# A change to a kernel

A Trainium2 kernel in Tile for eight cores. Each change is traced through the code before it is run; then its result is given, and at the end why.

## The inputs

From the reference program:

~~~python
kernel_name = 'mk_seq_postln_d2_jaxref_r8_9a316b'
~~~

The reference program's inputs, by name, type and shape, before any split over the cores:

~~~text
L0_attn_x: bfloat16 [16, 256, 128]
L0_attn_q_w: bfloat16 [16, 64, 128]
L0_attn_q_b: bfloat16 [16, 1, 64]
L0_attn_k_w: bfloat16 [16, 64, 128]
L0_attn_k_b: bfloat16 [16, 1, 64]
L0_attn_v_w: bfloat16 [16, 64, 128]
L0_attn_v_b: bfloat16 [16, 1, 64]
L0_attn_l_w: bfloat16 [128, 1024]
L0_attn_l_b: bfloat16 [1, 128]
L0_ffn_gate_w: bfloat16 [64, 128]
L0_ffn_gate_bias: bfloat16 [64]
L0_ffn_Wg: bfloat16 [64, 88, 128]
L0_ffn_Wu: bfloat16 [64, 88, 128]
L0_ffn_Wd: bfloat16 [64, 128, 88]
L0_ffn_Sg: bfloat16 [176, 128]
L0_ffn_Su: bfloat16 [176, 128]
L0_ffn_Sd: bfloat16 [128, 176]
L1_attn_wq: bfloat16 [128, 128]
L1_attn_bq: bfloat16 [128]
L1_attn_wk: bfloat16 [128, 128]
L1_attn_bk: bfloat16 [128]
L1_attn_wv: bfloat16 [128, 128]
L1_attn_bv: bfloat16 [128]
L1_attn_wo: bfloat16 [128, 128]
L1_attn_bo: bfloat16 [128]
L1_attn_rot_cos: bfloat16 [512, 4]
L1_attn_rot_sin: bfloat16 [512, 4]
L1_ffn_CB: bfloat16 [128, 128]
L1_ffn_SCB: bfloat16 [128]
L1_ffn_bias: bfloat16 [128]
~~~

## The kernel

This version passes the check below.

~~~python
import contextlib
import numpy as np
import ml_dtypes
import concourse.bass as bass
from concourse import mybir
BF = mybir.dt.bfloat16
F32 = mybir.dt.float32
AF = mybir.ActivationFunctionType
OP = mybir.AluOpType
AX = mybir.AxisListType
def input_shard_spec():
    return {"L0_attn_x": (("core_a", "core_b", "hbm"), None, None)}
def _consts():
    ident = np.eye(128, dtype=np.float32)
    sel = np.zeros((128, 4, 128), np.float32)
    for eg in range(4):
        for p in range(128):
            sel[eg * 16 + p // 8, eg, p] = 1.0
    p = np.arange(128)
    kmask = np.zeros((128, 64), np.float32)
    kmask[:] = (((p % 32) // 8)[:, None] == (np.arange(64) // 16)[None, :])
    vmask = np.zeros((128, 32), np.float32)
    vmask[:] = (((p % 64) // 16)[:, None] == (np.arange(32) // 8)[None, :])
    rep8 = (np.arange(128)[None, :] % 8 == p[:, None]).astype(np.float32)
    hsel = ((p % 32)[:, None] == ((p % 64) // 16)[None, :]).astype(np.float32)
    cen = np.eye(128, dtype=np.float32) - 1.0 / 128.0
    return np.concatenate([ident, sel.reshape(128, 512), kmask, vmask, rep8, cen, hsel], axis=1)
def kernel(tc, ins, outs):
    nc = tc.nc
    out = outs[0]
    PE, DVE, ACT, POOL, SP = nc.tensor, nc.vector, nc.scalar, nc.gpsimd, nc.sync
    cst_d = nc.inline_tensor(_consts().astype(ml_dtypes.bfloat16), name="cst_bf")
    id32_d = nc.inline_tensor(np.eye(128, dtype=np.float32), name="cst_id32")
    with (
        tc.sbuf_pool(name="w", bufs=1) as W,
        tc.sbuf_pool(name="work", bufs=2) as S,
        tc.psum_pool(name="ps", bufs=4) as PS,
        tc.psum_pool(name="pm", bufs=2) as PM,
        tc.psum_pool(name="pacc", bufs=2) as PA,
        contextlib.ExitStack() as stack,
        tc.manual_schedule(),
    ):
        def wt(shape, name, d=BF):
            return W.tile(shape, d, name=name)
        def mm(name="mm", d=F32):
            return PM.tile([128, 2048 // (4 if d == F32 else 2)], d, name=name, tag="mm")
        def sb(name="s"):
            return PS.tile([128, 512], F32, name=name, tag="s")
        x_d = ins["L0_attn_x"]
        xT = wt([128, 512], "xT")
        wkT = wt([128, 1024], "wkT")
        wqT = wt([128, 1024], "wqT")
        wvT = wt([128, 1024], "wvT")
        kb = wt([128, 8], "kb")
        vb = wt([128, 1024], "vb")
        cst = wt([128, 128 + 512 + 64 + 32 + 128 + 128 + 128], "cst")
        ident = cst[:, 0:128]
        sel = cst[:, 128:640].rearrange("p (g q) -> p g q", g=4)
        kmask = cst[:, 640:704]
        vmask = cst[:, 704:736]
        rep8 = cst[:, 736:864]
        cen = cst[:, 864:992]
        hsel = cst[:, 992:1120]
        id32 = wt([128, 128], "id32", F32)
        xtok = wt([128, 4, 128], "xtok")
        def hpd(k):
            return ins[k][:, :, :].rearrange("h p d -> (h p) d")
        def bload(eng, key, n, name, pool=None):
            t = (pool or wt)([128, n], name)
            eng.dma_start(out=t[:], in_=ins[key][:, :].flatten().partition_broadcast(128)
                          if len(ins[key].shape) == 2 else ins[key][:].partition_broadcast(128))
            return t
        wdn = [wt([128, 16, 88], f"wdn{g}") for g in range(4)]
        lwT = wt([128, 8, 128], "lwT")
        gwT = wt([128, 64], "gwT")
        sgT = wt([128, 176], "sgT")
        suT = wt([128, 176], "suT")
        wgT = [wt([128, 128, 11], f"wgT{g}") for g in range(4)]
        wuT = [wt([128, 128, 11], f"wuT{g}") for g in range(4)]
        sdn = wt([128, 176], "sdn")
        def load_wdn(g):
            SP.dma_start(out=wdn[g][:], in_=ins["L0_ffn_Wd"][g * 16:(g + 1) * 16].rearrange("e h i -> h e i"))
        idb = wt([128, 128], "idb")
        idle = wt([128, 512], "idle")
        DVE.memset(idle[:], 0.0)
        def keep_clock(t, n):
            for _ in range(n):
                PE.matmul(t[:], idle[:, 0:128], idle[:], start=True, stop=True)
        ACT.dma_start(
            out=xtok[:].rearrange("p (b i) d -> p b (i d)", b=2),
            in_=x_d[:, :, :].rearrange("b (p i) d -> p b (i d)", i=2))
        ACT.dma_start(out=idb[:], in_=cst_d[:, 0:128])
        POOL.dma_start(out=kb[:], in_=ins["L0_attn_k_b"][:, :, :].flatten().rearrange("(a q) -> q a", q=128))
        mhalf = wt([128, 2], "mhalf", F32)
        POOL.memset(mhalf[:], -0.5)
        SP.dma_start_transpose(wkT[:], hpd("L0_attn_k_w"))
        SP.dma_start_transpose(wqT[:], hpd("L0_attn_q_w"))
        SP.dma_start_transpose(wvT[:], hpd("L0_attn_v_w"))
        SP.dma_start(out=vb[:], in_=ins["L0_attn_v_b"][:, :, :].flatten().partition_broadcast(128))
        lb = bload(POOL, "L0_attn_l_b", 128, "lb")
        POOL.dma_start(out=id32[:], in_=id32_d[:, :])
        gb = bload(POOL, "L0_ffn_gate_bias", 64, "gb")
        SP.dma_start(out=cst[:], in_=cst_d[:, :])
        load_wdn(0)
        SP.dma_start_transpose(lwT[:], ins["L0_attn_l_w"][:, :])
        SP.dma_start_transpose(gwT[:], ins["L0_ffn_gate_w"][:, :])
        SP.dma_start_transpose(sgT[:], ins["L0_ffn_Sg"][:, :])
        SP.dma_start_transpose(suT[:], ins["L0_ffn_Su"][:, :])
        SP.dma_start(out=sdn[:], in_=ins["L0_ffn_Sd"][:, :])
        for g in range(4):
            SP.dma_start_transpose(wgT[g][:].rearrange("d p a -> d (p a)"),
                                   ins["L0_ffn_Wg"][g * 16:(g + 1) * 16].rearrange("e i d -> (e i) d"))
            SP.dma_start_transpose(wuT[g][:].rearrange("d p a -> d (p a)"),
                                   ins["L0_ffn_Wu"][g * 16:(g + 1) * 16].rearrange("e i d -> (e i) d"))
            if g < 3:
                load_wdn(g + 1)
        sq = {}
        for k in ("wk", "wq", "wv", "wo"):
            sq[k] = wt([128, 128], k + "T1")
            SP.dma_start_transpose(sq[k][:], ins["L1_attn_" + k][:, :])
        cbT0 = wt([128, 128], "cbT0")
        SP.dma_start_transpose(cbT0[:], ins["L1_ffn_CB"][:, :])
        keep_clock(sb("clk"), 9)
        for b in range(2):
            xp = mm("xp", BF)
            for i in range(2):
                PE.transpose(xp[:, i * 128:(i + 1) * 128], xtok[:, 2 * b + i, :], idb[:])
            DVE.tensor_copy(xT[:, b * 256:(b + 1) * 256].rearrange("d (p i) -> d i p", i=2),
                            xp[:, :256].rearrange("d (i p) -> d i p", i=2))
        keep_clock(sb("clk"), 2)
        gbh = wt([128, 64], "gbh", F32)
        POOL.tensor_scalar(gbh[:], gb[:], 0.5, None, op0=OP.add)
        xr = wt([128, 4, 128], "xr", F32)
        POOL.tensor_tensor(xr[:], xtok[:], lb[:].unsqueeze(1).to_broadcast([128, 4, 128]), op=OP.add)
        wdT = [wt([128, 11, 128], f"wdT{g}") for g in range(4)]
        sdT = wt([128, 2, 128], "sdT")
        def prep_wd(k):
            tp = mm("wdp", BF)
            if k == 6:
                for s in range(2):
                    PE.transpose(tp[:88, s * 128:(s + 1) * 128], sdn[:, s * 88:(s + 1) * 88], ident)
                DVE.tensor_copy(sdT[:88].rearrange("p s h -> p (s h)"), tp[:88, :256])
                return
            idx = list(range(k * 8, min(k * 8 + 8, 44)))
            for n, t in enumerate(idx):
                g, a = divmod(t, 11)
                PE.transpose(tp[:, n * 128:(n + 1) * 128],
                             wdn[g][:].rearrange("h e i -> h (e i)")[:, a:1408:11], ident)
            n0 = 0
            while n0 < len(idx):
                g, a = divmod(idx[n0], 11)
                n1 = n0
                while n1 < len(idx) and idx[n1] // 11 == g:
                    n1 += 1
                DVE.tensor_copy(wdT[g][:, a:a + n1 - n0, :],
                                tp[:, n0 * 128:n1 * 128].rearrange("p (a h) -> p a h", h=128))
                n0 = n1
        P1 = {}
        def load_l1():
            P1["scb"] = bload(SP, "L1_ffn_SCB", 128, "scb")
            P1["fb"] = bload(SP, "L1_ffn_bias", 128, "fb")
            P1["bocol"] = wt([128, 1], "bocol")
            SP.dma_start(out=P1["bocol"][:], in_=ins["L1_attn_bo"][:].unsqueeze(1))
            P1["won"] = wt([128, 128], "won")
            SP.dma_start(out=P1["won"][:], in_=ins["L1_attn_wo"][:, :])
            bvr = P1["bvr"] = wt([128, 64], "bvr")
            r8 = P1["r8"] = wt([8, 34], "r8")
            SP.dma_start(out=r8[:, 0:16], in_=ins["L1_attn_bq"][:].rearrange("(c d) -> d c", d=8))
            SP.dma_start(out=r8[:, 16:32], in_=ins["L1_attn_bk"][:].rearrange("(c d) -> d c", d=8))
            for two in range(2):
                SP.dma_start(out=r8[two:8:2, 32:33], in_=ins["L1_attn_rot_cos"][256].unsqueeze(1))
                SP.dma_start(out=r8[two:8:2, 33:34], in_=ins["L1_attn_rot_sin"][256].unsqueeze(1))
            for half in range(2):
                SP.dma_start(
                    out=bvr[half * 64:(half + 1) * 64, :].rearrange("p (j d) -> p j d", d=8),
                    in_=ins["L1_attn_bv"][:].rearrange("(j c d) -> c j d", c=2, d=8)[half].partition_broadcast(64))
            csd = P1["csd"] = wt([128, 8], "csd")
            SP.dma_start(out=csd[:, 0:4], in_=ins["L1_attn_rot_cos"][256].partition_broadcast(128))
            SP.dma_start(out=csd[:, 4:8], in_=ins["L1_attn_rot_sin"][256].partition_broadcast(128))
        load_l1()
        wks = wt([128, 16, 4, 8], "wks")
        wqs = wt([128, 16, 4, 8], "wqs")
        bks = wt([128, 16], "bks")
        kmf = wt([128, 4], "kmf", F32)
        cbT = wt([128, 128], "cbT")
        W2 = wt([128, 130], "W2")
        WO2 = wt([128, 130], "WO2")
        woc = wt([128, 128], "woc")
        fbc = wt([128, 128], "fbc", F32)
        ceps = wt([128, 1], "ceps", F32)
        eps = wt([128, 1], "eps", F32)
        POOL.memset(eps[:], 1e-5)
        r8s = wt([128, 34], "r8s", F32)
        bqr = r8s[:, 0:16]
        def prep_l1():
            sq2 = wt([128, 8], "sq2", F32)
            csd = P1["csd"]
            POOL.tensor_tensor(sq2[:], csd[:], csd[:], op=OP.mult)
            c2 = wt([128, 4], "c2", F32)
            POOL.tensor_tensor(c2[:], sq2[:, 0:4], sq2[:, 4:8], op=OP.add)
            kscale = wt([128, 4], "kscale", F32)
            POOL.tensor_scalar(kscale[:], c2[:], float(1.0 / np.sqrt(8.0)), None, op0=OP.mult)
            wk_sc = wt([128, 128], "wk_sc")
            POOL.tensor_tensor(
                wk_sc[:].rearrange("m (c k two) -> m c k two", c=16, two=2),
                sq["wk"][:].rearrange("m (c k two) -> m c k two", c=16, two=2),
                kscale[:].unsqueeze(1).unsqueeze(3).to_broadcast([128, 16, 4, 2]), op=OP.mult)
            POOL.tensor_copy(wks[:], wk_sc[:].rearrange("m (c d) -> m c d", d=8).unsqueeze(2).to_broadcast([128, 16, 4, 8]))
            POOL.tensor_copy(wqs[:], sq["wq"][:].rearrange("m (c d) -> m c d", d=8).unsqueeze(2).to_broadcast([128, 16, 4, 8]))
            r8p = mm("r8p")
            PE.matmul(r8p[:, :34], rep8[:8], P1["r8"][:], start=True, stop=True)
            DVE.tensor_copy(r8s[:], r8p[:, :34])
            cq2 = wt([128, 2], "cq2", F32)
            POOL.tensor_tensor(cq2[:], r8s[:, 32:34], r8s[:, 32:34], op=OP.mult)
            krow = wt([128, 1], "krow", F32)
            POOL.tensor_tensor(krow[:], cq2[:, 0:1], cq2[:, 1:2], op=OP.add)
            POOL.tensor_scalar(bks[:], r8s[:, 16:32], krow[:], float(1.0 / np.sqrt(8.0)), op0=OP.mult, op1=OP.mult)
            POOL.tensor_copy(kmf[:], kmask[:, 0:64:16])
            sc127 = wt([128, 128], "sc127", F32)
            POOL.tensor_scalar(sc127[:], P1["scb"][:], 1.0 / 127.0, None, op0=OP.mult)
            POOL.tensor_tensor(cbT[:], cbT0[:], sc127[:], op=OP.mult)
        def prep_fb():
            st = S.tile([128, 2, 6], F32, name="st")
            mv = S.tile([128, 2, 2], F32, name="mv")
            for k, t in enumerate((P1["fb"], sq["wo"])):
                DVE.bn_stats(st[:, k, :], t[:])
            for k in range(2):
                DVE.bn_aggr(mv[:, k, :], st[:, k, :])
            POOL.tensor_scalar(fbc[:], P1["fb"][:], mv[:, 0, 0:1], None, op0=OP.subtract)
            POOL.tensor_scalar(woc[:], sq["wo"][:], mv[:, 1, 0:1], None, op0=OP.subtract)
            POOL.tensor_scalar(ceps[:], mv[:, 0, 1:2], 1e-5, None, op0=OP.add)
        def cross(w):
            junk = S.tile([128, 128], BF, name="sqj")
            tot = S.tile([128, 1], F32, name="tot")
            DVE.scalar_tensor_tensor(junk[:], w[:, 0:128], 2.0 / 128.0, fbc[:], op0=OP.mult, op1=OP.mult,
                                     accum_out=tot[:])
            POOL.tensor_copy(w[:, 128:129], tot[:])
            POOL.tensor_tensor(w[:, 129:130], tot[:], w[:, 128:129], op=OP.subtract)
        def prep_w2(k):
            if k == 0:
                wp = mm("wp")
                PE.matmul(wp[:, :128], cen, cbT[:], start=True, stop=False)
                PE.matmul(wp[:, :128], cen, ident, start=False, stop=True)
                w2f = S.tile([128, 128], F32, name="w2f")
                rsum = S.tile([128, 1], F32, name="rsum")
                ACT.activation(w2f[:], wp[:, :128], AF.Copy, accum_out=rsum[:])
                mean = S.tile([128, 1], F32, name="mean")
                POOL.tensor_scalar(mean[:], rsum[:], 1.0 / 128.0, None, op0=OP.mult)
                POOL.tensor_scalar(W2[:, 0:128], w2f[:], mean[:], None, op0=OP.subtract)
            elif k == 1:
                cross(W2)
                wp2 = mm("wp2")
                PE.matmul(wp2[:, :128], P1["won"][:], W2[:, 0:128], start=True, stop=True)
                ACT.activation(WO2[:, 0:128], wp2[:, :128], AF.Copy)
            else:
                cross(WO2)
        def layernorm(zp, res, y, fill):
            z = S.tile([128, 2, 128], F32, name="z")
            DVE.tensor_tensor(z[:], zp, res, op=OP.add)
            st = S.tile([128, 2, 6], F32, name="st")
            mv = S.tile([128, 2, 2], F32, name="mv")
            for i in range(2):
                DVE.bn_stats(st[:, i, :], z[:, i, :])
            for i in range(2):
                DVE.bn_aggr(mv[:, i, :], st[:, i, :])
            ve = S.tile([128, 2], F32, name="ve")
            POOL.tensor_scalar(ve[:], mv[:, :, 1], 1e-5, None, op0=OP.add)
            rs = S.tile([128, 2], F32, name="rs")
            POOL.tensor_tensor(rs[:], ve[:], mhalf[:], op=OP.pow)
            fill()
            for i in range(2):
                DVE.tensor_scalar(y[:, i, :], z[:, i, :], mv[:, i, 0:1], rs[:, i:i + 1],
                                  op0=OP.subtract, op1=OP.mult)
        every = wt([128, 2, 8, 256], "every")
        mine = wt([128, 2, 256], "mine")
        ccs = []
        col = contextlib.ExitStack()
        def enter_collective():
            ccs.append(col.enter_context(
                tc.collective(replica_groups=[list(range(8))], shared_outs=[every[:]], sems=2)))
        DEN_LO, DEN_HI = 1.0e-15, 1.0e25
        N_OK = 128 * 576
        okc = wt([128, 3], "okc", F32)
        den0s = wt([128, 64], "den0s", F32)
        ones = wt([128, 1], "ones", F32)
        POOL.memset(ones[:], 1.0)
        total_i = wt([1, 1], "total_i", mybir.dt.int32)
        def in_range(k, v, lo, hi):
            n = v.shape[1]
            le = S.tile([128, n], BF, name=f"le{n}")
            both = S.tile([128, n], BF, name=f"both{n}")
            DVE.tensor_scalar(le[:], v, hi, None, op0=OP.is_le)
            return lambda: DVE.scalar_tensor_tensor(both[:], v, lo, le[:], op0=OP.is_ge, op1=OP.mult,
                                                    accum_out=okc[:, k:k + 1])
        def count_ok(cp):
            for k in range(3):
                PE.matmul(cp[:1, 0:1], ones[:], okc[:, k:k + 1], start=(k == 0), stop=(k == 2))
            return lambda: DVE.tensor_copy(total_i[:], cp[:1, 0:1])
        def forward(safe):
            def prep(f, *a):
                if not safe:
                    f(*a)
            l0 = contextlib.ExitStack()
            W0 = l0.enter_context(tc.sbuf_pool(name="l0", bufs=1))
            def w0(shape, name, d=BF):
                return W0.tile(shape, d, name=name)
            NEG, POS = -1.0e30, 1.0e30
            gsx = wt([128, 4, 12], "gsx", F32)
            POOL.memset(gsx[:], NEG)
            V = w0([128, 4, 1024], "V")
            qT = w0([128, 8, 512], "qT")
            kT = w0([128, 8, 512], "kT")
            den0 = wt([128, 2, 8, 2, 2], "den0", F32)
            rden0 = wt([128, 2, 8, 2, 2], "rden0", F32)
            ctxT = w0([128, 8, 512], "ctxT")
            x1 = wt([128, 4, 128], "x1", F32)
            x1T = wt([128, 512], "x1T")
            x1Tl = wt([128, 512], "x1Tl")
            def proj_qk(hp):
                kp = mm()
                PE.matmul(kp[:], wkT[:, hp * 128:(hp + 1) * 128], xT[:], start=True, stop=True)
                DVE.tensor_scalar(kT[:, hp, :], kp[:], kb[:, hp:hp + 1], None, op0=OP.add)
                qp = mm()
                PE.matmul(qp[:], wqT[:, hp * 128:(hp + 1) * 128], xT[:], start=True, stop=True)
                if hp % 2 == 0 or hp == 1:
                    ACT.activation(qT[:, hp, :], qp[:], AF.Copy)
                else:
                    DVE.tensor_copy(qT[:, hp, :], qp[:])
            def proj_v(tt, half):
                vp = mm()
                PE.matmul(vp[:], xT[:, tt * 128:(tt + 1) * 128], wvT[:, half * 512:(half + 1) * 512], start=True, stop=True)
                DVE.tensor_tensor(V[:, tt, half * 512:(half + 1) * 512], vp[:], vb[:, half * 512:(half + 1) * 512], op=OP.add)
            def scores(b, hp):
                E = W0.tile([128, 2, 2, 256], BF, name="E", bufs=6)
                sps = [sb("s0"), sb("s1")]
                for kt in range(2):
                    for hl in range(2):
                        r = slice(hl * 64, hl * 64 + 64)
                        c0 = b * 256 + kt * 128
                        PE.matmul(sps[hl][:, kt * 256:(kt + 1) * 256], kT[r, hp, c0:c0 + 128],
                                  qT[r, hp, b * 256:(b + 1) * 256], start=True, stop=True)
                if safe:
                    mx = W0.tile([128, 2, 2], F32, name="mx", bufs=2)
                    nmx = W0.tile([128, 2, 2], F32, name="nmx", bufs=2)
                    for hl in range(2):
                        DVE.tensor_reduce(mx[:, hl], sps[hl][:].rearrange("p (k q) -> p k q", k=2), axis=AX.X, op=OP.max)
                    DVE.tensor_scalar(nmx[:], mx[:], -0.125, None, op0=OP.mult)
                for hl in range(2):
                    for kt in range(2):
                        ACT.activation(E[:, hl, kt, :], sps[hl][:, kt * 256:(kt + 1) * 256], AF.Exp,
                                       bias=nmx[:, hl, kt:kt + 1] if safe else 0.0,
                                       scale=0.125, accum_out=den0[:, b, hp, kt, hl:hl + 1])
                return E
            cps = {}
            def scale_v(b, hp):
                DVE.reciprocal(rden0[:, b, hp], den0[:, b, hp])
                vs = W0.tile([128, 2, 2, 64], BF, name="vs", bufs=5)
                POOL.tensor_tensor(
                    vs[:], V[:, 2 * b:2 * b + 2, hp * 128:(hp + 1) * 128].rearrange("p k (h e) -> p k h e", h=2),
                    rden0[:, b, hp].unsqueeze(3).to_broadcast([128, 2, 2, 64]), op=OP.mult)
                return vs
            def ctx(b, hp, E, vs):
                if hp % 2 == 0:
                    cps[b] = PA.tile([128, 512], F32, name="cp", tag="acc")
                cp = cps[b]
                for kt in range(2):
                    for hl in range(2):
                        PE.matmul(cp[hl * 64:hl * 64 + 64, (hp % 2) * 256:(hp % 2) * 256 + 256], vs[:, kt, hl, :],
                                  E[:, hl, kt, :], start=(kt == 0), stop=(kt == 1))
                if hp % 2 == 1:
                    DVE.tensor_copy(ctxT[:, hp - 1:hp + 1, b * 256:(b + 1) * 256],
                                    cp[:].rearrange("p (h q) -> p h q", h=2))
            yps = {}
            def oproj(b, hps):
                if b not in yps:
                    yps[b] = mm("yp")
                for hp in hps:
                    for i in range(2):
                        PE.matmul(yps[b][:, i * 128:(i + 1) * 128], ctxT[:, hp, b * 256 + i:(b + 1) * 256:2], lwT[:, hp, :],
                                  start=(hp == 0 and i == 0), stop=(hp == 7 and i == 1))
            def ln1(b, fill):
                layernorm(yps[b][:, :256].rearrange("p (i d) -> p i d", i=2), xr[:, 2 * b:2 * b + 2, :],
                          x1[:, 2 * b:2 * b + 2, :], fill)
            def x1_t(b):
                tp = mm("tp")
                for i in range(2):
                    PE.transpose(tp[:, i * 128:(i + 1) * 128], x1[:, 2 * b + i, :], id32[:])
                cs = slice(b * 256, (b + 1) * 256)
                ACT.activation(x1T[:, cs], tp[:, :256], AF.Copy)
                DVE.tensor_tensor(x1Tl[:, cs], tp[:, :256], x1T[:, cs], op=OP.subtract)
            def half_tile(n, b):
                R, wg, wu, _ = weights(n)
                gu = sb("gu")
                cs = slice(b * 256, (b + 1) * 256)
                PE.matmul(gu[:R, 0:256], wg, x1T[:, cs], start=True, stop=True)
                PE.matmul(gu[:R, 256:512], wu, x1T[:, cs], start=True, stop=True)
                if b == 0:
                    live[n] = (S.tile([128, 512], BF, name="A0", bufs=HALF), S.tile([128, 512], BF, name="U0", bufs=HALF))
                A, U = live[n]
                ACT.activation(A[:R, cs], gu[:R, 0:256], AF.Silu)
                ACT.activation(U[:R, cs], gu[:R, 256:512], AF.Copy)
            tiles = [("s", s) for s in range(2)] + [(g, a) for g in range(4) for a in range(11)]
            NT, EARLY, HALF = len(tiles), 14, 8
            live = {}
            def weights(n):
                g, a = tiles[n]
                if g == "s":
                    return 88, sgT[:, a * 88:(a + 1) * 88], suT[:, a * 88:(a + 1) * 88], sdT[:88, a, :]
                return 128, wgT[g][:, :, a], wuT[g][:, :, a], wdT[g][:, a, :]
            steps = [(b, hp) for b in range(2) for hp in range(8)]
            extra = {1: [lambda: proj_v(0, 0), lambda: proj_v(1, 0)],
                     3: [lambda: proj_v(0, 1)], 4: [lambda: proj_v(1, 1)], 6: [lambda: prep(prep_wd, 0)],
                     7: [lambda: proj_v(2, 0), lambda: proj_v(3, 0)], 8: [lambda: prep(prep_wd, 1)],
                     9: [lambda: proj_v(2, 1), lambda: prep(prep_wd, 2)], 10: [lambda: proj_v(3, 1)], 11: [lambda: prep(prep_wd, 4)],
                     12: [lambda: oproj(0, range(8)), lambda: ln1(0, lambda: prep(prep_wd, 6))], 13: [lambda: prep(prep_wd, 3)],
                     14: [lambda: x1_t(0)]}
            pend, pend2 = [], []
            proj_qk(0)
            keep_clock(sb("clk"), 2)
            for n, (b, hp) in enumerate(steps):
                pend.append((b, hp, scores(b, hp)))
                if n == 0:
                    proj_qk(1)
                if b == 0 and hp + 2 < 8:
                    proj_qk(hp + 2)
                for f in extra.get(n, []):
                    f()
                if len(pend) > 1:
                    pb, ph, E = pend.pop(0)
                    pend2.append((pb, ph, E, scale_v(pb, ph)))
                if len(pend2) > 2:
                    ctx(*pend2.pop(0))
            pb, ph, E = pend.pop(0)
            pend2.append((pb, ph, E, scale_v(pb, ph)))
            half_tile(0, 0)
            ctx(*pend2.pop(0))
            half_tile(1, 0)
            ctx(*pend2.pop(0))
            ctx(*pend2.pop(0))
            oproj(1, range(6))
            half_tile(2, 0)
            oproj(1, (6, 7))
            ln1(1, lambda: prep(prep_wd, 5))
            for n in range(3, HALF):
                half_tile(n, 0)
            x1_t(1)
            prep(prep_l1)
            DVE.tensor_copy(den0s[:], den0[:].rearrange("p b h k l -> p (b h k l)"))
            lg = mm("lg")
            for tt in range(4):
                cs = slice(tt * 128, (tt + 1) * 128)
                PE.matmul(lg[:, tt * 64:(tt + 1) * 64], x1T[:, cs], gwT[:], start=True, stop=False)
                PE.matmul(lg[:, tt * 64:(tt + 1) * 64], x1Tl[:, cs], gwT[:], start=False, stop=True)
            th = wt([128, 256], "th", F32)
            ACT.activation(th[:], lg[:, :256], AF.Tanh, scale=0.5)
            sc = wt([128, 4, 64], "sc", F32)
            scc = wt([128, 4, 64], "scc", F32)
            DVE.scalar_tensor_tensor(scc[:], th[:].rearrange("p (a e) -> p a e", a=4), 0.5,
                                     gbh[:].unsqueeze(1).to_broadcast([128, 4, 64]), op0=OP.mult, op1=OP.add)
            DVE.tensor_scalar(sc[:].rearrange("p a e -> p (a e)"), th[:], 0.5, 0.5, op0=OP.mult, op1=OP.add)
            g3 = scc[:].rearrange("p a (g e) -> p (a g) e", e=8)
            hi = wt([128, 32, 4], "hi", F32)
            lo = wt([128, 32, 4], "lo", F32)
            DVE.tensor_tensor(hi[:], g3[:, :, 0:4], g3[:, :, 4:8], op=OP.max)
            DVE.tensor_tensor(lo[:], g3[:, :, 0:4], g3[:, :, 4:8], op=OP.min)
            for n in (2, 1):
                nh = wt([128, 32, n], f"hi{n}", F32)
                nl = wt([128, 32, n], f"lo{n}", F32)
                na = wt([128, 32, n], f"la{n}", F32)
                DVE.tensor_tensor(na[:], hi[:, :, 0:n], hi[:, :, n:2 * n], op=OP.min)
                DVE.tensor_tensor(nl[:], lo[:, :, 0:n], lo[:, :, n:2 * n], op=OP.max)
                DVE.tensor_tensor(nl[:], nl[:], na[:], op=OP.max)
                DVE.tensor_tensor(nh[:], hi[:, :, 0:n], hi[:, :, n:2 * n], op=OP.max)
                hi, lo = nh, nl
            DVE.tensor_tensor(gsx[:, :, 0:8], hi[:].rearrange("p (a g) o -> p a (g o)", a=4),
                              lo[:].rearrange("p (a g) o -> p a (g o)", a=4), op=OP.add)
            g8 = wt([128, 4, 8], "g8", F32)
            grep = wt([128, 4, 12], "grep", F32)
            for tt in range(4):
                DVE.max(g8[:, tt, :], gsx[:, tt, 0:8])
            DVE.memset(g8[:, :, 4:8], NEG)
            for tt in range(4):
                DVE.match_replace(grep[:, tt, :], g8[:, tt, :], gsx[:, tt, :], POS)
            gm = wt([128, 4, 8], "gm", F32)
            DVE.tensor_scalar(gm[:], grep[:, :, 0:8], 1.0e29, None, op0=OP.is_ge)
            msk = wt([128, 4, 64], "msk", F32)
            DVE.tensor_tensor(msk[:].rearrange("p a (g e) -> p (a g) e", e=8), g3,
                              gm[:].rearrange("p a g -> p (a g)").unsqueeze(2).to_broadcast([128, 32, 8]), op=OP.mult)
            e8 = wt([128, 4, 8], "e8", F32)
            rep = wt([128, 4, 64], "rep", F32)
            sw = wt([128, 4, 64], "sw", F32)
            swn = wt([128, 4], "swn", F32)
            for tt in range(4):
                DVE.max(e8[:, tt, :], msk[:, tt, :])
            for tt in range(4):
                DVE.match_replace(rep[:, tt, :], e8[:, tt, :], msk[:, tt, :], POS)
            for tt in range(4):
                DVE.scalar_tensor_tensor(sw[:, tt, :], rep[:, tt, :], 1.0e29, sc[:, tt, :], op0=OP.is_ge, op1=OP.mult,
                                         accum_out=swn[:, tt:tt + 1])
            swe = wt([128, 4], "swe", F32)
            DVE.tensor_scalar(swe[:], swn[:], 1e-20, None, op0=OP.add)
            swr = wt([128, 4], "swr", F32)
            DVE.reciprocal(swr[:], swe[:])
            rw = wt([128, 4, 64], "rw")
            for tt in range(4):
                DVE.tensor_scalar(rw[:, tt, :], sw[:, tt, :], swr[:, tt:tt + 1], 2.5, op0=OP.mult, op1=OP.mult)
            def rw_t():
                rwp = mm("rwp", BF)
                for tt in range(4):
                    PE.transpose(rwp[:64, tt * 128:(tt + 1) * 128], rw[:, tt, :], ident)
                DVE.tensor_copy(rwT[:], rwp[:64, :512])
            def rw_bcast(g):
                bp = mm("bp")
                PE.matmul(bp[:], sel[:64, g, :], rwT[:], start=True, stop=True)
                if g > 1:
                    ACT.activation(rwb[g][:], bp[:], AF.Copy)
                else:
                    DVE.tensor_copy(rwb[g][:], bp[:])
            rwT = wt([64, 512], "rwT")
            rwb = [wt([128, 512], f"rwb{g}") for g in range(4)]
            l0.close()
            moe = contextlib.ExitStack()
            M = moe.enter_context(tc.sbuf_pool(name="moe", bufs=1))
            acc = PA.tile([128, 512], F32, name="acc", tag="acc")
            clk = PA.tile([128, 512], F32, name="clk", tag="acc")
            def up_gate(n, by_act):
                R, wg, wu, _ = weights(n)
                pool = mm if n % 3 == 2 and n >= EARLY else sb
                gp, up = pool("gp"), pool("up")
                PE.matmul(gp[:R], wg, x1T[:], start=True, stop=True)
                PE.matmul(up[:R], wu, x1T[:], start=True, stop=True)
                A = M.tile([128, 512], BF, name="A", bufs=EARLY - HALF + 7)
                ACT.activation(A[:R], gp[:R], AF.Silu)
                if by_act:
                    U = M.tile([128, 512], BF, name="U", bufs=EARLY - HALF + 6)
                    ACT.activation(U[:R], up[:R], AF.Copy)
                    up = U
                live[n] = (A, up)
            def gate1(n, eng):
                R = weights(n)[0]
                A, U = live[n]
                g = tiles[n][0]
                if g == "s":
                    H = M.tile([128, 512], BF, name="H", bufs=10)
                    DVE.tensor_tensor(H[:R], U[:R], A[:R], op=OP.mult)
                    live[n] = (H, None)
                    return
                B = M.tile([128, 512], BF, name="B", bufs=8)
                if eng is POOL:
                    POOL.tensor_tensor(B[:], U[:], rwb[g][:], op=OP.mult)
                    live[n] = (B, A[:])
                else:
                    DVE.tensor_tensor(B[:], U[:], A[:], op=OP.mult)
                    live[n] = (B, rwb[g][:])
            def gate2(n):
                B, other = live[n]
                if other is not None:
                    H = M.tile([128, 512], BF, name="H", bufs=10)
                    DVE.tensor_tensor(H[:], B[:], other, op=OP.mult)
                    live[n] = (H, None)
                ready.append(n)
            order, ready = [], []
            def down(n):
                R, _, _, wd = weights(n)
                H, _ = live.pop(n)
                for tt in range(4):
                    PE.matmul(acc[:, tt * 128:(tt + 1) * 128], H[:R, tt * 128:(tt + 1) * 128], wd,
                              start=(len(order) == 0 and tt == 0), stop=(len(order) == NT - 1 and tt == 3))
                order.append(n)
            for n in range(HALF):
                half_tile(n, 1)
                if n % 2:
                    keep_clock(clk, 1)
            for n in range(HALF, EARLY - 2):
                up_gate(n, True)
                keep_clock(clk, 1)
            gate1(0, DVE)
            rw_t()
            gate1(1, DVE)
            up_gate(EARLY - 2, True)
            rw_bcast(0)
            rw_bcast(1)
            up_gate(EARLY - 1, True)
            ready += [0, 1]
            gate1(2, POOL)
            for m in (3, 4):
                gate1(m, DVE)
            for m in (3, 4):
                gate2(m)
            back = list(range(5, EARLY))
            fast, slow, prev = [], [(EARLY + 1, 2)], None
            for n in range(EARLY, NT + 1):
                if n < NT:
                    up_gate(n, n % 2 == 0)
                    if n % 2 == 0:
                        gate1(n, POOL)
                while len(ready) > (2 if n < NT - 5 else 2 + n - (NT - 5)):
                    down(ready.pop(0))
                if prev is not None and prev % 2:
                    gate1(prev, DVE)
                if back and n % 5 in (0, 2):
                    m = back.pop(0)
                    if n % 5:
                        gate1(m, DVE)
                        fast.append(m)
                    else:
                        gate1(m, POOL)
                        slow.append((n + 2, m))
                if fast:
                    gate2(fast.pop(0))
                if prev is not None:
                    if prev % 2:
                        fast.append(prev)
                    else:
                        slow.append((n + 1, prev))
                while slow and slow[0][0] <= n:
                    gate2(slow.pop(0)[1])
                prev = n
                if n in (EARLY + 2, EARLY + 8):
                    rw_bcast(2 if n == EARLY + 2 else 3)
                if n == EARLY + 6:
                    prep(prep_fb)
                if n in (EARLY + 9, EARLY + 14, EARLY + 18):
                    prep(prep_w2, (EARLY + 9, EARLY + 14, EARLY + 18).index(n))
                if n == EARLY + 12 and not safe:
                    in_range(0, den0s[:], DEN_LO, DEN_HI)()
            rest = fast + [m for _, m in slow]
            for m in back:
                gate1(m, DVE)
                if rest:
                    gate2(rest.pop(0))
                rest.append(m)
                while len(ready) > 2:
                    down(ready.pop(0))
            for m in rest:
                gate2(m)
            for m in ready:
                down(m)
            keep_clock(clk, 7)
            ACT.preload_act_table_set("natural_log_exp_and_others")
            moe.close()
            l1 = contextlib.ExitStack()
            W1 = l1.enter_context(tc.sbuf_pool(name="l1", bufs=1))
            def w1(shape, name, d=BF):
                return W1.tile(shape, d, name=name)
            if not safe:
                enter_collective()
            x2 = w1([128, 4, 128], "x2")
            x2T = w1([128, 2, 256], "x2T")
            Kb = w1([128, 2, 16, 64], "Kb")
            Qa = w1([128, 2, 8, 16], "Qa", F32)
            Qf = w1([128, 2, 2, 16, 8], "Qf")
            Vn = w1([128, 8, 64], "Vn")
            Vb = w1([128, 8, 8, 32], "Vb")
            x2bT = w1([128, 2, 256], "x2bT")
            wv_e = sq["wv"][:].rearrange("m (j c d) -> m c j d", c=2, d=8)
            kmb = kmask.unsqueeze(1).to_broadcast([128, 8, 64])
            bvr = P1["bvr"]
            def bn(z):
                st = S.tile([128, 2, 6], F32, name="st")
                for i in range(2):
                    DVE.bn_stats(st[:, i, :], z[:, i, :])
                return st
            def rstd(st, on_act=True):
                mv = S.tile([128, 2, 2], F32, name="mv")
                for i in range(2):
                    DVE.bn_aggr(mv[:, i, :], st[:, i, :])
                lv = S.tile([128, 2], F32, name="lv")
                rs = S.tile([128, 2], F32, name="rs")
                if on_act:
                    ACT.activation(lv[:], mv[:, :, 1], AF.Ln, bias=eps[:])
                    ACT.activation(rs[:], lv[:], AF.Exp, scale=-0.5)
                else:
                    POOL.tensor_scalar(lv[:], mv[:, :, 1], 1e-5, None, op0=OP.add)
                    POOL.tensor_tensor(rs[:], lv[:], mhalf[:], op=OP.pow)
                return mv, rs
            def stats(z, on_act=True):
                return rstd(bn(z), on_act)
            def normed(y, z, mv, rs):
                for i in range(2):
                    DVE.tensor_scalar(y[:, i, :], z[:, i, :], mv[:, i, 0:1], rs[:, i:i + 1],
                                      op0=OP.subtract, op1=OP.mult)
            def ln2_z(b):
                z = S.tile([128, 2, 128], F32, name="z")
                DVE.tensor_tensor(z[:], acc[:, b * 256:(b + 1) * 256].rearrange("p (i d) -> p i d", i=2),
                                  x1[:, 2 * b:2 * b + 2, :], op=OP.add)
                return z
            def x2_transpose(b):
                tp = mm("tp2", BF)
                for i in range(2):
                    PE.transpose(tp[:, i * 128:(i + 1) * 128], x2[:, 2 * b + i, :], ident)
                if b == 0:
                    keep_clock(clk, 2)
                src = tp[:, :256].rearrange("d (i p) -> d i p", i=2)
                dst = x2T[:, b, :].rearrange("d (p i) -> d i p", i=2)
                DVE.tensor_copy(dst, src)
            def l1_res(b):
                POOL.tensor_tensor(x2bT[:, b], x2T[:, b], P1["bocol"][:].to_broadcast([128, 256]), op=OP.add)
            def l1_proj(b, wsrc, half, pool, bias=None):
                kp = pool("kp")
                if bias is not None:
                    PE.matmul(kp[:], ident, bias[:, half * 8:half * 8 + 8].unsqueeze(2).to_broadcast([128, 8, 64]),
                              start=True, stop=False)
                def run():
                    for c8 in range(8):
                        c = half * 8 + c8
                        for g in range(4):
                            PE.matmul(kp[g * 32:(g + 1) * 32, c8 * 64:(c8 + 1) * 64],
                                      wsrc[:, c].rearrange("m h d -> m (h d)"),
                                      x2T[:, b, g * 64:(g + 1) * 64], start=bias is None,
                                      stop=bias is None or c8 == 7)
                    return kp[:].rearrange("r (c t) -> r c t", c=8)
                return run
            def l1_k(b, half):
                cs = slice(half * 8, half * 8 + 8)
                DVE.tensor_tensor(Kb[:, b, cs], l1_proj(b, wks, half, mm, bks)(), kmb, op=OP.mult)
            def l1_qsum(b, half, h, kp):
                i4 = "r (c i) t -> r c i t"
                acc_ = Qa[:, half].rearrange(i4, i=2)
                prev = bqr[:, half * 8:half * 8 + 8].unsqueeze(2).to_broadcast([128, 8, 16]).rearrange(i4, i=2)
                dst = Qf[:, b, :, :, half * 4:half * 4 + 4].rearrange("r i t c -> r c i t")
                DVE.scalar_tensor_tensor(dst if h == 3 else acc_, kp[:, :, h * 16:(h + 1) * 16].rearrange(i4, i=2),
                                         kmf[:, h:h + 1], acc_ if h else prev, op0=OP.mult, op1=OP.add)
            def l1_vproj(b):
                vp = mm("vp1")
                PE.matmul(vp[:, :256], ident, bvr[:].unsqueeze(1).to_broadcast([128, 4, 64]), start=True, stop=False)
                for g in range(4):
                    for c2i in range(2):
                        PE.matmul(vp[c2i * 64:(c2i + 1) * 64, g * 64:(g + 1) * 64],
                                  x2T[:, b, g * 64:(g + 1) * 64], wv_e[:, c2i], start=False, stop=g == 3)
                src = vp[:, :256].rearrange("p (a f) -> p a f", a=4)
                if b == 0:
                    ACT.activation(Vn[:, 0:4], src, AF.Copy)
                else:
                    DVE.tensor_copy(Vn[:, 4:8], src)
            def l1_vb(a, eng):
                eng.tensor_tensor(Vb[:, a].rearrange("p j (h d) -> p j h d", d=8),
                                  Vn[:, a].rearrange("p (j d) -> p j d", d=8).unsqueeze(2).to_broadcast([128, 8, 4, 8]),
                                  vmask.rearrange("p (h d) -> p h d", d=8).unsqueeze(1).to_broadcast([128, 8, 4, 8]),
                                  op=OP.mult)
            nmT = w1([128, 2, 256], "nmT")
            def l1_max(b):
                mh = S.tile([128, 2, 2, 4, 4], F32, name="mh")
                for g in range(4):
                    r = slice(g * 32, (g + 1) * 32)
                    for i in range(2):
                        for half in range(2):
                            sp = sb("smax")
                            PE.matmul(sp[:], Qf[r, b, i].rearrange("r t c -> r (t c)"),
                                      Kb[r, b, half * 8:half * 8 + 8].rearrange("r c t -> r (c t)"),
                                      start=True, stop=True, tile_position=(g * 32, 0))
                            DVE.tensor_reduce(mh[:, half, i, g], sp[:].rearrange("q (c h t) -> q h c t", c=8, h=4),
                                              axis=AX.XY, op=OP.max)
                nm = S.tile([128, 2, 4, 32], BF, name="nm")
                POOL.memset(nm[:], 0.0)
                for i in range(2):
                    top = S.tile([128, 4, 4], F32, name="top")
                    DVE.tensor_tensor(top[:], mh[:, 0, i], mh[:, 1, i], op=OP.max)
                    DVE.tensor_scalar(nm[:, i, :, 0:4], top[:], -1.0, None, op0=OP.mult)
                tp = mm("tpm", BF)
                for i in range(2):
                    PE.transpose(tp[:, i * 128:(i + 1) * 128], nm[:, i].rearrange("q g h -> q (g h)"), ident)
                DVE.tensor_copy(nmT[:, b], tp[:, :256])
            def l1_scores(b, jp):
                if safe and jp == 0:
                    l1_k(b, 1)
                    l1_max(b)
                E1 = W1.tile([128, 4, 512], BF, name="E1", bufs=3)
                sps = [sb(f"l1s{g}") for g in range(4)]
                for g in range(4):
                    for j2 in range(2):
                        j = jp * 2 + j2
                        r = slice(g * 32, (g + 1) * 32)
                        PE.matmul(sps[g][:, j2 * 256:(j2 + 1) * 256],
                                  Kb[r, b, 2 * j:2 * j + 2, :].rearrange("r c t -> r (c t)"),
                                  Qf[r, b].rearrange("r i t c -> r (i t c)"), start=True, stop=not safe,
                                  tile_position=(g * 32, 0))
                        if safe:
                            PE.matmul(sps[g][:, j2 * 256:(j2 + 1) * 256], hsel[r, :], nmT[r, b], start=False, stop=True,
                                      tile_position=(g * 32, 0))
                for g in range(4):
                    ACT.activation(E1[:, g, :], sps[g][:], AF.Exp)
                return E1
            nds = {}
            def l1_pv(b, jp, E1):
                if jp == 0:
                    nds[b] = PA.tile([128, 512], F32, name="nd", tag="acc")
                nd = nds[b]
                for j2 in range(2):
                    j = jp * 2 + j2
                    for wi in range(2):
                        for g in range(4):
                            r = slice(g * 32, (g + 1) * 32)
                            PE.matmul(nd[r, wi * 256:(wi + 1) * 256],
                                      Vb[:, b * 4 + g, j, :] if wi == 0 else vmask,
                                      E1[:, g, j2 * 256:(j2 + 1) * 256],
                                      start=(j == 0 and wi == 0), stop=(j == 7 and wi == 1),
                                      tile_position=(0, g * 32))
            def l1_o(b):
                nd = nds[b]
                rd = S.tile([128, 256], F32, name="rd")
                oT = S.tile([128, 256], BF, name="oT")
                check = None
                if b == 0:
                    DVE.reciprocal(rd[:], nd[:, 256:512])
                else:
                    ld = S.tile([128, 256], F32, name="ld")
                    ACT.activation(ld[:], nd[:, 256:512], AF.Ln)
                    ACT.activation(rd[:], ld[:], AF.Exp, scale=-1.0)
                    if not safe:
                        check = in_range(2, ld[:], float(np.log(DEN_LO)), float(np.log(DEN_HI)))
                DVE.tensor_tensor(oT[:], nd[:, 0:256], rd[:], op=OP.mult)
                if not safe:
                    (check or in_range(1, nd[:, 256:512], DEN_LO, DEN_HI))()
                return oT
            def l1_out(b):
                zp, fp = mm("zp"), mm("fp")
                for i in range(2):
                    PE.matmul(zp[:, i * 128:(i + 1) * 128], x2bT[:, b, i:256:2], cen, start=(i == 0), stop=False)
                for i in range(2):
                    PE.matmul(fp[:, i * 130:(i + 1) * 130], x2bT[:, b, i:256:2], W2[:], start=(i == 0), stop=False)
                return zp, fp
            def l1_fin(b, zp, fp, oT):
                for i in range(2):
                    PE.matmul(zp[:, i * 128:(i + 1) * 128], oT[:, i * 128:(i + 1) * 128], woc[:], start=False, stop=(i == 1))
                for i in range(2):
                    PE.matmul(fp[:, i * 130:(i + 1) * 130], oT[:, i * 128:(i + 1) * 128], WO2[:], start=False, stop=(i == 1))
                fpv = fp[:, 0:260].rearrange("p (i d) -> p i d", i=2)
                ss, bb, lv, rs, t, v, lv4, rs4 = [
                    S.tile([128, 2], F32, name=k) for k in ("ss", "bb", "lv", "rs", "t", "v", "lv4", "rs4")]
                z4 = S.tile([128, 2, 128], F32, name="z4")
                def var(view):
                    st = S.tile([128, 2, 6], F32, name="st")
                    mv = S.tile([128, 2, 2], F32, name="mv")
                    for i in range(2):
                        DVE.bn_stats(st[:, i, :], view[:, i, 0:128])
                    for i in range(2):
                        DVE.bn_aggr(mv[:, i, :], st[:, i, :])
                    return mv
                if b == 0:
                    mv = var(zp[:, 0:256].rearrange("p (i d) -> p i d", i=2))
                    POOL.tensor_scalar(lv[:], mv[:, :, 1], 1e-5, None, op0=OP.add)
                    POOL.tensor_tensor(rs[:], lv[:], mhalf[:], op=OP.pow)
                else:
                    for i in range(2):
                        junk = S.tile([128, 128], BF, name="sqa")
                        ACT.activation(junk[:], zp[:, i * 128:(i + 1) * 128], AF.Square, accum_out=ss[:, i:i + 1])
                    ACT.activation(lv[:], ss[:], AF.Ln, bias=eps[:], scale=1.0 / 128.0)
                    ACT.activation(rs[:], lv[:], AF.Exp, scale=-0.5)
                aa = var(fpv)
                if b == 1 and not safe:
                    count_ok(sb("count"))()
                DVE.tensor_copy(bb[:], fpv[:, :, 128])
                DVE.tensor_tensor(bb[:], bb[:], fpv[:, :, 129], op=OP.add)
                for i in range(2):
                    DVE.scalar_tensor_tensor(t[:, i:i + 1], aa[:, i, 1:2], rs[:, i:i + 1], bb[:, i:i + 1],
                                             op0=OP.mult, op1=OP.add)
                DVE.tensor_tensor(v[:], t[:], rs[:], op=OP.mult)
                if b == 0:
                    POOL.tensor_scalar(lv4[:], v[:], ceps[:], None, op0=OP.add)
                    POOL.tensor_tensor(rs4[:], lv4[:], mhalf[:], op=OP.pow)
                else:
                    ACT.activation(lv4[:], v[:], AF.Ln, bias=ceps[:])
                    ACT.activation(rs4[:], lv4[:], AF.Exp, scale=-0.5)
                for i in range(2):
                    DVE.scalar_tensor_tensor(z4[:, i, :], fpv[:, i, 0:128], rs[:, i:i + 1], fbc[:],
                                             op0=OP.mult, op1=OP.add)
                def store():
                    for i in range(2):
                        dst = mine[:, b, i * 128:(i + 1) * 128]
                        if b == 0:
                            POOL.tensor_scalar(dst, z4[:, i, :], rs4[:, i:i + 1], None, op0=OP.mult)
                        elif i == 1:
                            ACT.activation(dst, z4[:, i, :], AF.Identity, scale=rs4[:, i:i + 1])
                        else:
                            DVE.tensor_scalar(dst, z4[:, i, :], rs4[:, i:i + 1], None, op0=OP.mult)
                return store
            z0 = ln2_z(0)
            s0 = stats(z0)
            z1 = ln2_z(1)
            st1 = bn(z1)
            kq = [l1_proj(0, wks, 0, mm, bks), l1_proj(0, wqs, 0, sb), l1_proj(0, wqs, 1, sb)]
            normed(x2[:, 0:2, :], z0, *s0)
            s1 = rstd(st1)
            x2_transpose(0)
            q0, q1 = kq[1](), kq[2]()
            k0 = kq[0]().rearrange("r c (h t) -> r c h t", h=4)
            for h in range(4):
                ACT.activation(Kb[:, 0, 0:4, h * 16:(h + 1) * 16], k0[:, 0:4, h], AF.Identity, scale=kmf[:, h:h + 1])
            l1_vproj(0)
            for h in range(4):
                l1_qsum(0, 0, h, q0)
                l1_qsum(0, 1, h, q1)
            for a in range(3):
                l1_vb(a, POOL)
            keep_clock(clk, 4)
            E = {(0, 0): l1_scores(0, 0)}
            DVE.tensor_tensor(Kb[:, 0, 4:8], k0[:, 4:8].rearrange("r c h t -> r c (h t)"), kmb[:, 0:4], op=OP.mult)
            normed(x2[:, 2:4, :], z1, *s1)
            l1_vb(3, DVE)
            x2_transpose(1)
            if not safe:
                l1_k(0, 1)
            q2 = [l1_proj(1, wqs, 0, lambda name: PA.tile([128, 512], F32, name=name, tag="acc"))(),
                  l1_proj(1, wqs, 1, mm)()]
            for h in range(4):
                for half in range(2):
                    l1_qsum(1, half, h, q2[half])
            l1_res(0)
            def piece1():
                l1_vproj(1)
                for a in range(4, 8):
                    l1_vb(a, POOL)
            def piece4():
                if not safe:
                    l1_k(1, 1)
                l1_res(1)
            def piece6():
                l1_fin(0, *l1_out(0), oTs.pop(0))()
            pieces = {0: piece1, 1: lambda: l1_k(1, 0), 2: piece4, 5: piece6}
            oTs = []
            seq = [(b, jp) for b in range(2) for jp in range(4)]
            for n, s_ in enumerate(seq):
                if n < 7:
                    E[seq[n + 1]] = l1_scores(*seq[n + 1])
                l1_pv(*s_, E.pop(s_))
                if n in pieces:
                    pieces[n]()
                if n < 7:
                    keep_clock(mm("clk"), 0 if n in pieces else 1)
                if n == 3:
                    oTs.append(l1_o(0))
            outs1 = l1_out(1)
            oT1 = l1_o(1)
            l1_fin(1, *outs1, oT1)()
            l1.close()
        forward(False)
        n_ok = nc.values_load(total_i[0:1, 0:1], min_val=0, max_val=N_OK)
        with tc.If(n_ok < N_OK, preferred_fallthrough_block=False):
            forward(True)
        cc = ccs[0]
        for b in range(2):
            cc.remote_dma_broadcast_einops(every[:, b], mine[:, b], remote_sem=cc.sems[b], repeat="R p f -> S p R f")
        for b in range(2):
            cc.wait_inc(cc.sems[b], 16, acquire=[every[:, b]])
        col.close()
        for b in range(2):
            SP.dma_start(
                out=out[:, :, :].rearrange("(r b) (p i) d -> b p r (i d)", b=2, i=2)[b], in_=every[:, b])
~~~

## The check

Each version is built for the chip and then run in the instruction-level simulator with its race detector on. The run must end, and the outputs must be finite and agree with the reference within bounds. A version can fail by a data race, a semaphore race, a deadlock, NaN or inf, wrong values, a read of memory that it has not written, or a refusal by the build. The simulator fills memory that was never written with NaN and refuses most reads of bytes that still belong to an earlier tile. Tile gives a tile its slot at its first write; tiles of one tag take their slots in the order in which the code first writes them, while other ready work may be reordered; a deadlock over slots is found when the kernel is built. The race detector takes semaphore waits and drains, with what follows from them, as order. Queue order serves between TensorE's matmuls and transposes, except in the row-tile case below; on another engine it does not order a compute instruction's write after an earlier compute instruction's read, whatever the distance. It also counts as data races, when nothing orders them, two engines on one PSUM bank and 32-partition quadrant, reads included; two matmuls from different row tiles of one tiling mode into one bank and quadrant; and two Pool instructions in which different Q7 cores both read or both write the same 16 partitions, the cores being counted from each operand's start partition. A wait on an engine's compute instruction covers its earlier compute instructions. Most reads of SBUF or PSUM bytes last written under another tensor's name are refused, padding included.

## Change 1, to the kernel above

~~~diff
--- before.py
+++ after.py
@@ -278,7 +278,7 @@
         def enter_collective():
             ccs.append(col.enter_context(
                 tc.collective(replica_groups=[list(range(8))], shared_outs=[every[:]], sems=2)))
-        DEN_LO, DEN_HI = 1.0e-15, 1.0e25
+        DEN_LO, DEN_HI = 1.0e-15, 300.0
         N_OK = 128 * 576
         okc = wt([128, 3], "okc", F32)
         den0s = wt([128, 64], "den0s", F32)
@@ -894,8 +894,12 @@
             for a in range(3):
                 l1_vb(a, POOL)
             keep_clock(clk, 4)
+            def k_rest():
+                DVE.tensor_tensor(Kb[:, 0, 4:8], k0[:, 4:8].rearrange("r c h t -> r c (h t)"), kmb[:, 0:4], op=OP.mult)
+            if safe:
+                k_rest()
             E = {(0, 0): l1_scores(0, 0)}
-            DVE.tensor_tensor(Kb[:, 0, 4:8], k0[:, 4:8].rearrange("r c h t -> r c (h t)"), kmb[:, 0:4], op=OP.mult)
+            prep(k_rest)
             normed(x2[:, 2:4, :], z1, *s1)
             l1_vb(3, DVE)
             x2_transpose(1)
~~~

### Trace

1. Hunk 1 changes `DEN_HI` from 1.0e25 to 300.0; it feeds three `in_range` calls, hence `okc`, `total_i` and the `tc.If`. Hunk 2 wraps the write of `Kb[:, 0, 4:8]` (SBUF, pool l1, read from PSUM tile `k0`, tag "mm") in `k_rest`. With `safe` it is called before `l1_scores(0, 0)`; otherwise `prep(k_rest)` calls it in its old place.

2. Unsafe pass: `prep` runs `f(*a)` when `not safe`, so the write keeps its old position. Each pass makes exactly one call. `k0` and `kmb` are bound earlier. Instruction order is unchanged here.

3. What does 300 do? `N_OK = 128 * 576` = 73728, from 64 + 256 + 256 columns. The `den0s` values are sums of 256 exponentials, about 256 when scores are near zero, so 300 is easily passed by some. The third check uses log(300), about 5.70, on `ld`, consistently. Any miss makes `n_ok < N_OK` and runs `forward(True)`. The inputs' scale is not printed, so both branches must be right. A low count is still in 0..73728, and the fp32 sum is exact.

4. Does the safe pass read `Kb` before it is written? `l1_scores(0, 0)` calls `l1_k(0, 1)`, writing c 8..15, then `l1_max(0)`, whose half 0 reads `Kb[r, b, 0:8]`. ACT has written c 0..3; c 4..7 come from `k_rest`, now issued earlier. With the old order those bytes would have been read unwritten. All sixteen c now precede the read.

5. Slots of "mm" (2) there: `k0` in one, `tp2` then `vp1` in the other. In safe, `k_rest` is `k0`'s last reader and precedes `l1_k`'s tile and then `tpm`, so both slots free without needing later work. For b = 1, `l1_k(1, 0)` runs at n = 1 and `l1_scores(1, 0)` is issued at n = 3, so c 0..7 exist; `l1_k(1, 1)` fills the rest. `piece4` skips its own copy in safe.

6. Is `l1_max` itself sound? Each `smax` is a 512-column fp32 tile, one bank, tag "s" with 4 slots. Sixteen matmuls from row tiles g each own a tile, and reuse waits for the DVE reduction. `mh[:, half, i, g]` is [128, 4], matching "q h c t" over XY. `nm` is memset whole, then its `0:4` is overwritten; the transpose reads it whole. Columns i*128 + (t c) match the query columns of `l1_scores`.

7. Accumulation with `hsel`: for j2 = 0, start, then the add; for j2 = 1, start again. The Trainium skill's PSUM page says `first_mm` clears bits over the bank but not data. The j2 = 0 group is finished by then, so nothing is lost. Both matmuls use row tile g in bank `sps[g]`. `hsel` row h adds -max to outputs with (m%64)//16 == h, within cst columns 992..1119. The bf16 rounding of the maximum cancels between numerator and `vmask` denominator.

8. Safe layer 0: `mx[:, hl]` is written for hl 0 and 1, `nmx` is -0.125 times it, and Exp uses scale 0.125 with that bias. `den0` sums over queries per key, and `scale_v` divides by the same sum, so the shift cancels. ACT reads each score bank after `nmx`, which depends on the DVE reductions, so the two engines do not meet there.

9. Do skipped preparations leave anything unwritten? `wdT`, `sdT`, `wks`, `wqs`, `W2`, `WO2`, `woc`, `fbc` and `ceps` come from W and were written by the first pass. The pools l0, moe and l1 reopen, and their tiles are rewritten: `V`, `qT`, `kT`, `Kb`, `Qf`, `Vb` before reads. `l1_o` and `l1_fin` skip the counting in safe.

10. Does the branch upset the collective? `enter_collective` runs only unsafe, and `ccs[0]` is used after the If. `mine` is rewritten for both b before the broadcast. Cores may differ in branch, but each waits with `wait_inc(cc.sems[b], 16, ...)`, which a late peer merely delays.

11. Forecast: no fault found. The riskiest access is `l1_max(0)` reading `Kb[r, 0, 4:8]` in the safe pass; `if safe: k_rest()` before `l1_scores(0, 0)` closes it. The residue is a fallback that may now really run, whose values traced through agree with the unshifted form. A pass is expected.

Verdict before the run: it passes the check (chance of passing: 86 in 100).

### Result

The version passed the check.

## Why change 1 passed

A near version read memory that it had not written, or went out of bounds:

~~~text
concourse.bass_interp.WorkerFailure: Worker process crashed during simulation: 1 (exit code 1), 2 (exit code 1), 3 (exit code 1), 4 (exit code 1), 5 (exit code 1), 6 (exit code 1), 7 (exit code 1), 8 (exit code 1)
Worker 1 raised RuntimeError: Attempt to read data for sbuf tensor Kb_3876 (id: 676) accessed memory that's potentially conflicting with
- A_3712 (line 532, id: 643)
(The other workers' errors are in this exception's `raised`, and on stderr.)
~~~

From that version to this one:

~~~diff
--- before.py
+++ after.py
@@ -895,6 +895,10 @@
                 l1_vb(a, POOL)
             keep_clock(clk, 4)
+            def k_rest():
+                DVE.tensor_tensor(Kb[:, 0, 4:8], k0[:, 4:8].rearrange("r c h t -> r c (h t)"), kmb[:, 0:4], op=OP.mult)
+            if safe:
+                k_rest()
             E = {(0, 0): l1_scores(0, 0)}
-            DVE.tensor_tensor(Kb[:, 0, 4:8], k0[:, 4:8].rearrange("r c h t -> r c (h t)"), kmb[:, 0:4], op=OP.mult)
+            prep(k_rest)
             normed(x2[:, 2:4, :], z1, *s1)
             l1_vb(3, DVE)
~~~

The change moves the only write of `Kb[:, 0, 4:8]` ahead of `l1_scores(0, 0)` in the safe pass. There that call runs `l1_max(0)`, whose half 0 reads `Kb[r, b, half * 8:half * 8 + 8]`, that is c 0 to 7. ACT has written only c 0 to 3, through `Kb[:, 0, 0:4, ...]`; `l1_k(0, 1)` writes c 8 to 15. `if safe:` followed by `k_rest()` supplies c 4 to 7 before that read.

The near version kept that write after `l1_scores(0, 0)`. Its message names a read of `Kb_3876` that met bytes of `A_3712`, a tile of the closed `moe` pool whose space `Kb` likely reuses. That is the unwritten c 4 to 7, refused by the check's rule on bytes of an earlier tile. All eight workers crashed.

The first pass can keep the late write: without `l1_max`, `l1_scores(0, 0)` reads only j = 0 and 1, c 0 to 3. `prep(k_rest)` runs it there, once.

By the diff the near version already had `DEN_HI` at 300.0, and its error arose in the safe arm: the first pass issues the same instructions in both versions, and only in the arm does a read of c 4 to 7 precede the write. The count that selects the arm comes from that unchanged first pass, so worker 1 at least takes the arm in the passing version too; no count is printed.

On a chip. No chip run of this version is shown, and a pass in the simulator leaves that open.

The trace in hindsight. Step 4 decided it: it names c 4 to 7 as unwritten under the old order and `k_rest` as the write that now precedes the read. Step 5's slot reading holds: `k0`'s last reader comes before the `tpm` allocation. Step 10 is inexact where it says that each core waits with `wait_inc`: that call executes nothing and holds no engine, it declares the count, and the final DMAs that read `every[:, b]` are what wait for it. Its conclusion stands. Step 3 left open whether the safe arm executes; the near version's message shows that it does, on worker 1 at least, and the pass then supports steps 6 to 10 for these inputs. Step 10 rests on the declared count of 16, which matches eight senders adding 2 each.

To carry over. When a fallback arm adds a reader of a whole tile, list which slices have been written at that point in that arm, and check that any write kept late for the main path is moved ahead of the new reader.
